# A change to a kernel

A Trainium2 kernel in raw Bass. Each change is traced through the code before it is run; then its result is given, and at the end why.

## The inputs

From the reference program:

~~~python
kernel_name = 'mk_adaln_d1_jaxref_r8_658952'
_drawn_inputs = setup_inputs
def setup_inputs(seed: int=0):
    np.random.seed(seed)
    _w = jnp.asarray
    def _L0_attn_setup():
        import jax, jax.numpy as jnp
        import numpy as np
        D = 128
        key = jax.random.key(seed)
        k0, k1, k2, k3 = jax.random.split(key, 4)
        x = jax.random.normal(k0, (4, 256, D), dtype=jnp.float32)
        Wk = jax.random.normal(k1, (D, D), dtype=jnp.float32) * 0.02
        Wq = jax.random.normal(k2, (D, D), dtype=jnp.float32) * 0.02
        Wv = jax.random.normal(k3, (D, D), dtype=jnp.float32) * 0.02
        return {'x': x, 'Wk': Wk, 'Wq': Wq, 'Wv': Wv}
    _L0_attn_in = _L0_attn_setup()
    def _L0_ffn_setup():
        import jax, jax.numpy as jnp
        import numpy as np
        B, S, H, E, K = (2, 128, 128, 8, 2)
        F = 4 * H
        key = jax.random.key(seed)
        ks = jax.random.split(key, 8)
        std = 0.02
        return {'x': jax.random.normal(ks[0], (B, S, H), jnp.float32), 'gate_w': jax.random.normal(ks[1], (E, H), jnp.float32) * (std / np.sqrt(H)), 'gate_bias': jnp.zeros((E,), jnp.float32), 'Wu': jax.random.normal(ks[2], (E, F, H), jnp.float32) * std, 'bu': jnp.zeros((E, F), jnp.float32), 'Wd': jax.random.normal(ks[3], (E, H, F), jnp.float32) * std, 'bd': jnp.zeros((E, H), jnp.float32), 'sWu': jax.random.normal(ks[4], (F, H), jnp.float32) * std, 'sbu': jnp.zeros((F,), jnp.float32), 'sWd': jax.random.normal(ks[5], (H, F), jnp.float32) * std, 'sbd': jnp.zeros((H,), jnp.float32)}
    _L0_ffn_in = _L0_ffn_setup()
    _L0_c = _w((lambda *s: np.random.randn(*s).astype(np.float32) * 0.05)(2, 128))
    _L0_wmod = _w((lambda *s: np.random.randn(*s).astype(np.float32) * 0.05)(128, 6 * 128) * 128 ** (-0.5))
    _d = {'L0_attn_x': _L0_attn_in['x'], 'L0_attn_Wk': _L0_attn_in['Wk'], 'L0_attn_Wq': _L0_attn_in['Wq'], 'L0_attn_Wv': _L0_attn_in['Wv'], 'L0_ffn_gate_w': _L0_ffn_in['gate_w'], 'L0_ffn_gate_bias': _L0_ffn_in['gate_bias'], 'L0_ffn_Wu': _L0_ffn_in['Wu'], 'L0_ffn_bu': _L0_ffn_in['bu'], 'L0_ffn_Wd': _L0_ffn_in['Wd'], 'L0_ffn_bd': _L0_ffn_in['bd'], 'L0_ffn_sWu': _L0_ffn_in['sWu'], 'L0_ffn_sbu': _L0_ffn_in['sbu'], 'L0_ffn_sWd': _L0_ffn_in['sWd'], 'L0_ffn_sbd': _L0_ffn_in['sbd'], 'L0_c': _L0_c, 'L0_wmod': _L0_wmod}
    _x0 = _d['L0_attn_x']
    _d['L0_attn_x'] = jax.random.normal(jax.random.fold_in(jax.random.key(seed), 1), (2, 2048, 128), dtype=_x0.dtype)
    del _x0
    return _d
def setup_inputs(seed=0):
    import zlib
    import numpy as np
    out = dict(_drawn_inputs(seed))
    spreads = {'L0_ffn_gate_bias': (0.0, 0.352),
     'L0_ffn_bu': (0.0, 0.8),
     'L0_ffn_bd': (0.0, 0.467),
     'L0_ffn_sbu': (0.0, 0.8),
     'L0_ffn_sbd': (0.0, 2.0)}
    factors = {'L0_attn_Wk': 8.0,
     'L0_attn_Wq': 8.0,
     'L0_attn_Wv': 8.0,
     'L0_ffn_gate_w': 5.202,
     'L0_ffn_Wu': 6.016,
     'L0_ffn_Wd': 5.437,
     'L0_ffn_sWu': 8.0,
     'L0_ffn_sWd': 8.0,
     'L0_c': 2.695,
     'L0_wmod': 2.765}
    for name, (base, spread) in spreads.items():
        noise = np.random.default_rng([zlib.crc32(name.encode()), seed]).standard_normal(out[name].shape)
        drawn = base * np.exp(spread * noise) if base else spread * noise
        out[name] = jnp.asarray(drawn.astype(out[name].dtype))
    for name, factor in factors.items():
        out[name] = (out[name] * factor).astype(out[name].dtype)
    return out
~~~

## The kernel

This version passes the check below. Parts that the changes do not touch are left out, as marked.

~~~python
from contextlib import ExitStack
import concourse.bass as bass
from concourse import mybir
ALU = mybir.AluOpType
ACT = mybir.ActivationFunctionType
F32 = mybir.dt.float32
F32R = mybir.dt.float32r
AX_X = mybir.AxisListType.X
P = 128
BLOCK = 512
TPB = BLOCK // P
MASKED = -1.0e30
# ... lines 13 to 22 left out
def adaln_attention_moe(nc, x, Wk, Wq, Wv, gate_w, gate_bias, Wu, bu, Wd, bd, sWu, sbu, sWd, sbd, c, wmod, out):
    NB, SEQ, D = x.shape
    E, F, _ = Wu.shape
    assert D == P and SEQ % BLOCK == 0 and F % P == 0
    NT = SEQ // P
    NQ = SEQ // BLOCK
    TILES = NB * NT
    FC = F // P
    SLOTS = E + 1
    NBLK = NB * NQ
    SUM_LAG = 3
    SCALE = float(D) ** -0.5
    NPAIR = NT // 2
    PAIR = 2 * P
    ORDER = pair_order(NB, NPAIR)
# ... lines 38 to 40 left out
    def chunks(i):
        return range(TILE[i][1] // TPB + 1)
    def key_tiles(i, k):
        t = TILE[i][1]
        return TPB if k < t // TPB else t % TPB + 1
# ... lines 46 to 61 left out
    FIRST = [(TILE.index((b, q * TPB)), b, q) for b in range(NB) for q in range(NQ)]
    BLOCKS = [(b, q) for _, b, q in sorted(FIRST)]
    STARTS = []
    for first, b, q in sorted(FIRST, reverse=True):
        STARTS.insert(0, min([first - PROJECT_AHEAD] + [n - 2 for n in STARTS[:1]]))
    STARTS[1] = min(STARTS[1], STARTS[0] + 2)
    NUMBER = {block: n for n, block in enumerate(BLOCKS)}
    LAST_TILE = [TILE.index((b, q * TPB + TPB - 1)) for b, q in BLOCKS]
    QRING = 3
    assert all(LAST_TILE[n - QRING] < STARTS[n] + 1 + QK for n in range(QRING, len(BLOCKS)) for QK in (1,))
    def phase(i, lag):
        return STARTS.index(i - lag) if i - lag in STARTS else None
    FINISH = [(added_at(ORDER.index((b, 2 * q + 1))), b, q) for b in range(NB) for q in range(NQ)]
    DONE = [(b, q) for _, b, q in sorted(FINISH)]
# ... lines 76 to 87 stand in the diff
    assert DONE == [(b, q) for b in range(NB) for q in range(NQ)]
    Y_BANK = (4, 7)
    RING = 5
    ring = []
    for i in range(FIRST_STEP, STEPS):
        if phase(i, X_QK) is not None:
            ring += [("q", phase(i, X_QK), 0), ("k", phase(i, X_QK), 0)]
        if phase(i, X_V) is not None:
            ring += [("v", phase(i, X_V), 0)]
        if 0 <= i < NTILE:
            ring += [("s", i, k) for k in chunks(i)]
        if weights_in(i) is not None:
            ring += [("w", weights_in(i), j) for j in range(2)]
    SLOT = {item: n for n, item in enumerate(ring)}
    turn = []
    for i in range(FIRST_STEP, STEPS):
        if phase(i, X_T) is not None:
            turn.append(("x", phase(i, X_T), 0))
        if added_in(i) is not None:
            turn.append(("o", added_in(i), 0))
        if second(i, Y_GATE) is not None:
            turn.append(("g", second(i, Y_GATE), 0))
        if second(i, Y_T) is not None:
            turn.append(("y", second(i, Y_T), 0))
        if turned_in(i) is not None:
            turn += [("p", turned_in(i), k) for k in chunks(turned_in(i))]
    TURN = {item: n for n, item in enumerate(turn)}
    def on_act(c):
        return c % 2 == 0
    def act_turns(c):
        return sum(on_act(n) for n in range(c))
    def dve_turns(c):
# ... lines 120 to 127 stand in the diff
    w_dram = nc.dram_tensor("route_scratch", (NB, NT, E, P), F32, kind="Internal").ap()
    with ExitStack() as ctx:
        def sb(name, shape, dt=F32):
            return ctx.enter_context(nc.sbuf_tensor(name, shape, dt))
        def sem(name):
            return ctx.enter_context(nc.semaphore(name))
        bank = [ctx.enter_context(nc.psum_tensor(f"bank{i}", [P, BLOCK], F32)) for i in range(8)]
        ident = sb("ident", [P, P])
        ident_r = sb("ident_r", [P, P], F32R)
        mask = sb("mask", [P, P])
        mask_r = sb("mask_r", [P, P], F32R)
        rows = sb("rows", [P, P])
        cols = sb("cols", [P, ROWS])
# ... lines 141 to 146 stand in the diff
        wqkv_hi = sb("wqkv_hi", [P, 3 * P], F32R)
        wqkv_lo = sb("wqkv_lo", [P, 3 * P], F32R)
        x_sb = sb("x_sb", [P, TILES * P])
        ln_const = sb("ln_const", [P, 4, TPB])
        EPS, MINUS_HALF, THREE_HALVES = range(3)
        stats = sb("stats", [P, 2, TPB, 6])
        moments = sb("moments", [P, 2, TPB, 2])
        ln_work = sb("ln_work", [P, 2, 4, TPB])
        rstd = sb("rstd", [P, 2, TPB])
        xn = sb("xn", [P, 2, BLOCK])
        xn2 = sb("xn2", [P, BLOCK])
        hT = sb("hT", [P, 2, BLOCK])
        hT_hi = sb("hT_hi", [P, 2, BLOCK], F32R)
        hT_lo = sb("hT_lo", [P, 2, BLOCK], F32R)
        h2T = sb("h2T", [P, BLOCK])
        h2_hi = sb("h2_hi", [P, TILES * P], F32R)
# ... lines 163 to 167 left out
        probsT = sb("probsT", [P, 2, NT * PAIR])
# ... lines 169 to 179 left out
        logits = sb("logits", [P, TILES * E])
        mod_raw = [bank[4][:, 0:6 * NB], bank[7][:, 0:6 * NB]]
        wmod_sb = probs[:, 0, 0:6 * P]
# ... lines 183 to 185 left out
        a_lo = kq_lo[:, 0:2 * FC * BLOCK].rearrange("p (u f) -> p u f", u=2)
        raw_up, raw_down = raw[:, 0, :, :], raw[:, 1, :, :]
        v_of = [v_sb[:, :], raw[:, :, :, :].rearrange("p j s f -> p (j s f)")]
        PCH = 2 * SEQ // BLOCK
        probs_at = probs[:, :, :].rearrange("p u (c k) -> p (u c) k", k=BLOCK)
        assert SEQ == FC * BLOCK and NT * PAIR == TILES * P and NB == 2
        acc = probsT[:, 0, :]
        w_bc = probsT[:, 1, :].rearrange("p (b t) -> p b t", b=NB)
        yw = xn
        accg = hT
        work = [v_sb[:, n * TILES * E:(n + 1) * TILES * E] for n in range(7)]
        score, tie, pick1, pick2 = (w.rearrange("p (n e) -> p n e", e=E) for w in work[0:4])
        weight = work[4]
# ... lines 199 to 204 stand in the diff
        pool_ready = sem("pool_ready")
        consts_r = sem("consts_r")
        rows_T, cols_ready = sem("rows_T"), sem("cols_ready")
        silu_exp, silu_ready, mod_mm, mods_ready = sem("silu_exp"), sem("silu_ready"), sem("mod_mm"), sem("mods_ready")
        dve_step = sem("dve_step")
        moments_ready, rstd_ready = sem("moments_ready"), sem("rstd_ready")
        pool_step = sem("pool_step")
        xn_ready, xT_done = sem("xn_ready"), sem("xT_done")
        h_hi_done, h_lo_done = sem("h_hi_done"), sem("h_lo_done")
        qk_done, v_mm, qk_hi_done, qk_lo_done, v_done = sem("qk_done"), sem("v_mm"), sem("qk_hi_done"), sem("qk_lo_done"), sem("v_done")
        score_done, neg_max_ready, exp_done = sem("score_done"), sem("neg_max_ready"), sem("exp_done")
# ... lines 216 to 222 stand in the diff
        a_hi_act = sem("a_hi_act")
        up_done, gelu_done, a_hi_done, a_lo_done = sem("up_done"), sem("gelu_done"), sem("a_hi_done"), sem("a_lo_done")
        START = 1
        down_done, yw_ready, acc_done = sem("down_done"), sem("yw_ready"), sem("acc_done")
        accg_ready, accT_done, out_ready, stored = sem("accg_ready"), sem("accT_done"), sem("out_ready"), sem("stored")
        x_tiles = x.rearrange("b (n p) d -> p b n d", p=P)
        out_tiles = out.rearrange("b (n p) d -> p b n d", p=P)
        x_view = x_sb[:, :].rearrange("p (b n d) -> p b n d", b=NB, n=NT)
        def tok(tile, n=1):
            return bass.ds(tile * P, n * P)
        def k_cols(n):
            b, q = BLOCKS[n]
            return slice(b * SEQ + q * BLOCK, b * SEQ + (q + 1) * BLOCK)
        def q_cols(n, tile=0, tiles=TPB):
            at = TILES * P + n % QRING * BLOCK + tile * P
            return slice(at, at + tiles * P)
        def mod(j, b):
            return mods[:, j * NB + b:j * NB + b + 1]
        block = ctx.enter_context(nc.Block())
        @block.sync
        def _(sync):
# ... lines 244 to 247 left out
            def load_x(n):
                b, q = BLOCKS[n]
                at = slice(q * TPB, (q + 1) * TPB)
# ... lines 251 to 258 left out
            sync.wait_ge(pv_done, NB * NPAIR)
            for s in (2, 3):
                load_raw(s, Wu[s - 1], Wd[s - 1])
            sync.wait_ge(weightT_ready, NB)
            sync.dma_start(w_dram.rearrange("b n e t -> (n e) b t"), weightT[:, :, :]).then_inc(weight_out, 16)
            sync.wait_ge(weight_out, 16)
            def load_weights_bc(s, e, b):
                sync.dma_start(w_bc[:, b, :].rearrange("p (n t) -> p n t", n=NT),
                               w_dram[b, :, e, :].rearrange("n (o t) -> o n t", o=1).broadcast_to([P, NT, P])
                               ).then_inc(w_bc_in[b], 16)
            for b in range(NB):
                load_weights_bc(1, 0, b)
            for s in range(2, SLOTS):
# ... lines 272 to 274 left out
                for b in range(NB):
                    sync.wait_ge(yw_ready, START + NBLK * (s - 1) + NQ * (b + 1))
                    load_weights_bc(s, s - 1, b)
            for n in range(NBLK):
                b, q = n // NQ, n % NQ
                sync.wait_ge(out_ready, n + 1)
                sync.dma_start(out_tiles[:, b, TPB * q:TPB * (q + 1), :],
                               x_view[:, b, TPB * q:TPB * (q + 1), :]).then_inc(stored, 16)
            sync.wait_ge(stored, 16 * NBLK)
        @block.gpsimd
        def _(pool):
            pool.sem_inc(acc_done, START)
            nc.gpsimd.memset(ident[:, :], 0.0).then_inc(pool_ready, 1)
            for n, value in ((EPS, LN_EPS), (MINUS_HALF, -0.5), (THREE_HALVES, 1.5)):
                last = nc.gpsimd.memset(ln_const[:, n, :], value)
            last.then_inc(pool_ready, 1)
            nc.gpsimd.memset(mask[:, :], 0.0).then_inc(pool_ready, 1)
            nc.gpsimd.iota(down_count[:, :], pattern=[[-1, E]], base=E, channel_multiplier=0,
                           allow_small_or_imprecise_dtypes=True).then_inc(pool_ready, 1)
            pool.wait_ge(pool_ready, 4)
            nc.gpsimd.affine_select(out=ident[:, :], in_=ident[:, :], compare_op=ALU.not_equal, fill=1.0, base=0,
# ... lines 296 to 299 left out
            def inverse_std(which):
                tt, k, var, r = nc.gpsimd.tensor_tensor, ln_const, moments[:, which, :, 1], rstd[:, which, :]
                v, guess, h, w = (ln_work[:, which, n, :] for n in range(4))
                turns[0] += 1
                pool.wait_ge(moments_ready, turns[0])
                tt(v, var, k[:, EPS, :], ALU.add).then_inc(pool_step, 1)
                pool.wait_ge(pool_step, own.next())
                tt(guess, v, k[:, MINUS_HALF, :], ALU.pow)
                tt(h, v, k[:, MINUS_HALF, :], ALU.mult).then_inc(pool_step, 1)
                pool.wait_ge(pool_step, own.next())
                tt(w, guess, guess, ALU.mult).then_inc(pool_step, 1)
                pool.wait_ge(pool_step, own.next())
                tt(w, w, h, ALU.mult).then_inc(pool_step, 1)
                pool.wait_ge(pool_step, own.next())
# ... lines 314 to 330 stand in the diff
                        u = s * NBLK + half * 2 + par
                        at = bass.ds(half * (2 * BLOCK) + par * BLOCK, BLOCK)
                        pool.wait_ge(yw_ready, START + u + 1)
                        pool.wait_ge(acc_done, START + u - NBLK)
                        nc.gpsimd.tensor_tensor(acc[:, at], acc[:, at], yw[:, par, :], ALU.add).then_inc(acc_done, 1)
        @block.tensor
        def _(pe):
            def transpose4(dst, src, n=TPB):
                for t in range(n):
                    last = nc.tensor.transpose(dst[:, t * P:(t + 1) * P], src[:, t * P:(t + 1) * P], ident[:, :])
                return last
            def three(dst, w_hi, w_lo, m_hi, m_lo, start, stop):
                nc.tensor.matmul(dst, w_hi, m_hi, start=start, stop=False)
                nc.tensor.matmul(dst, w_hi, m_lo, start=False, stop=False)
                return nc.tensor.matmul(dst, w_lo, m_hi, start=False, stop=stop)
            def weights_T(s, loads, dst=lambda j: bank[5 + j]):
                pe.wait_ge(raw_in[s % 2], 32 * loads)
                for j, src in ((0, raw_up), (1, raw_down)):
# ... lines 349 to 364 stand in the diff
                    kind, i, k = turn[n - 2]
                    if kind == "x":
                        pe.wait_ge(h_hi_done, i + 1)
                    elif kind == "o":
                        pe.wait_ge(x1_done, i + 1)
                    elif kind == "y":
                        pe.wait_ge(h2T_ready, i + 1)
                    elif kind == "g":
                        pe.wait_ge(logit_done, i + 1)
                    elif on_act(CHUNK[i] + k):
                        pe.wait_ge(pT_act, act_turns(CHUNK[i] + k) + 1)
                    else:
                        pe.wait_ge(pT_dve, dve_turns(CHUNK[i] + k) + 1)
                return bank[RING + n % 2]
            def wait_ring(item):
                n = SLOT[item]
                if n >= RING:
                    kind, i, k = ring[n - RING]
# ... lines 383 to 390 left out
                return bank[n % RING]
# ... lines 392 to 402 left out
            def project_v(n):
                w = slice(2 * P, 3 * P)
                dst = wait_ring(("v", n, 0))
                for t in range(TPB):
                    ts = slice(t * P, (t + 1) * P)
                    last = three(dst[:, ts], hT_hi[:, n % 2, ts], hT_lo[:, n % 2, ts], wqkv_hi[:, w],
                                 wqkv_lo[:, w], True, True)
                last.then_inc(v_mm, 1)
            def scores(i):
                b, t = TILE[i]
                n = NUMBER[b, t // TPB]
                pe.wait_ge(qk_lo_done, 2 * n + 2)
                q_at = q_cols(n, t % TPB, 1)
                for k in chunks(i):
# ... lines 417 to 420 left out
                    if k == t // TPB:
# ... lines 422 to 430 left out
            def pv(r, half):
# ... lines 432 to 440 left out
                for j in range(half * (p + 1), (half + 1) * (p + 1)):
                    lo = P if j == 2 * p + 1 else 0
                    mm = nc.tensor.matmul(bank[7][:, lo:PAIR], v_of[b][:, j * P:(j + 1) * P],
# ... lines 444 to 455 left out
            def gate(n):
                dst = wait_turn(("g", n, 0))
                pe.wait_ge(h2T_ready, n + 1)
                for t in range(TPB):
                    last = nc.tensor.matmul(dst[:, t * E:(t + 1) * E], h2T[:, t * P:(t + 1) * P],
                                            cols[:, ROW_GATE:ROW_GATE + E], start=True, stop=True)
                last.then_inc(gate_done, 1)
            def up(s, u, blk, at):
                for f in range(FC):
# ... lines 465 to 467 left out
                    three(bank[f][:, :], up_hi[:, s % 2, fs], up_lo[:, s % 2, fs], h2_hi[:, bass.ds(at, BLOCK)],
                          h2_lo[:, bass.ds(at, BLOCK)], True, True).then_inc(up_done, 1)
            def down(s, u, par):
                if not (isinstance(u, int) and u < 2):
                    pe.wait_ge(yw_ready, START + u - 1)
                for f in range(FC):
# ... lines 474 to 476 left out
                    mm = three(bank[Y_BANK[par]][:, :], down_hi[:, s % 2, fs], down_lo[:, s % 2, fs],
# ... lines 478 to 483 left out
                up(s, base + 1, 1, BLOCK)
                down(s, base, 0)
                if prefetch:
                    weights_T(s + 1, loads)
                with pe.Fori(1, NBLK // 2) as it:
                    up(s, base + it * 2, 0, it * (2 * BLOCK))
                    down(s, base + it * 2 - 1, 1)
                    up(s, base + it * 2 + 1, 1, it * (2 * BLOCK) + BLOCK)
                    down(s, base + it * 2, 0)
            def shared_unit(n):
                if n == 0:
                    pe.wait_ge(w_lo_done, 2)
                pe.wait_ge(h2_lo_done, n + 1)
# ... lines 497 to 504 stand in the diff
                    project_qk(phase(i, X_QK))
                if phase(i, X_V) is not None:
                    project_v(phase(i, X_V))
                if 0 <= i < NTILE:
                    scores(i)
                if added_in(i) is not None:
                    o_T(added_in(i))
                if second(i, Y_GATE) is not None:
                    gate(second(i, Y_GATE))
                if second(i, Y_T) is not None:
                    x2_T(second(i, Y_T))
                if pv_of(i):
# ... lines 517 to 526 stand in the diff
            for n in range(len(SHARED_AT), NBLK):
                shared_unit(n)
                if n == NBLK - 2:
                    pe.wait_ge(weight_ready, 1)
                    for b in range(NB):
                        last = nc.tensor.transpose(bank[6][:, b * P:(b + 1) * P],
                                                   weight[:, b * NT * E:(b + 1) * NT * E], ident[:, :])
                    last.then_inc(weightT_mm, 1)
            pe.wait_ge(weightT_ready, NB)
            with pe.Fori(0, (SLOTS - 3) // 2) as pair:
                for par in (1, 2):
                    n = pair * 2 + par
                    slot(par, n * NBLK, n, pair + 2, True)
            slot(SLOTS - 2, (SLOTS - 2) * NBLK, SLOTS - 2, (SLOTS - 1) // 2 + 1, True)
            def sum_T(n):
                pe.wait_ge(accg_ready, n + 1)
                if n >= 2:
                    pe.wait_ge(out_ready, n - 1)
                transpose4(bank[5 + n % 2], accg[:, n % 2, :]).then_inc(accT_done, 1)
            base = (SLOTS - 1) * NBLK
            pe.wait_ge(w_lo_done, 2 * SLOTS)
            for n in range(NBLK):
                up(SLOTS - 1, base + n, n % 2, n * BLOCK)
                down(SLOTS - 1 if n else SLOTS - 2, base + n - 1, (n - 1) % 2)
                if n >= SUM_LAG:
                    sum_T(n - SUM_LAG)
            down(SLOTS - 1, base + NBLK - 1, 1)
            for n in range(NBLK - SUM_LAG, NBLK):
# ... lines 555 to 564 stand in the diff
                act.dma_start(wmod_sb[:, at], wmod[:, at]).then_inc(wmod_in[part], 16)
            load_wmod(0)
            for j, w in enumerate((Wq, Wk, Wv)):
                act.dma_start(wqkv[:, j * P:(j + 1) * P], w).then_inc(qkv_in, 16)
            load_wmod(1)
            act.dma_start(gate_b[:, :], gate_bias.rearrange("(o e) -> o e", o=1).broadcast_to([P, E])
                          ).then_inc(gate_b_in, 16)
            def weights_hi(s, n_slot, src=lambda j: bank[5 + j]):
# ... lines 573 to 580 stand in the diff
                if n >= 2:
                    act.wait_ge(h_lo_done, n - 1)
                    act.wait_ge(v_mm, n - 1)
                if n == 0:
                    act.wait_ge(mods_ready, 1)
                src = bank[RING + TURN[("x", n, 0)] % 2]
                nc.scalar.activation(hT[:, n % 2, :], src[:, :], ACT.Identity, bias=mod(SA, b), scale=mod(CA, b))
                nc.scalar.activation(hT_hi[:, n % 2, :], src[:, :], ACT.Identity, bias=mod(SA, b),
                                     scale=mod(CA, b)).then_inc(h_hi_done, 1)
            def qk_high(n):
                act.wait_ge(qk_done, 2 * n + 1)
                if n >= QRING:
                    act.wait_ge(score_done, CHUNK[LAST_TILE[n - QRING] + 1])
                nc.scalar.activation(kq_hi[:, q_cols(n)], bank[SLOT["q", n, 0] % RING][:, :], ACT.Copy,
                                     scale=SCALE).then_inc(qk_hi_done, 1)
                act.wait_ge(qk_done, 2 * n + 2)
                nc.scalar.copy(kq_hi[:, k_cols(n)], bank[SLOT["k", n, 0] % RING][:, :]).then_inc(qk_hi_done, 1)
            def v_out(n):
                b, q = BLOCKS[n]
                act.wait_ge(v_mm, n + 1)
                nc.scalar.copy(v_of[b][:, q * BLOCK:(q + 1) * BLOCK],
                               bank[SLOT["v", n, 0] % RING][:, :]).then_inc(v_done, 1)
            def exps(i, k):
# ... lines 604 to 609 left out
                nc.scalar.activation(probs_at[:, c % PCH, 0:n], bank[SLOT["s", i, k] % RING][:, 0:n], ACT.Exp,
                                     bias=neg_max[:, i:i + 1],
                                     accum_out=exp_sum[:, i, k:k + 1]).then_inc(exp_done, 1)
            def probs_out(i, k):
                c = CHUNK[i] + k
                act.wait_ge(pT_done, c + 1)
                if i >= 4:
                    act.wait_ge(pv_done, i // 2 - 1)
                n = key_tiles(i, k)
                at = i % 2 * P
                dst = probsT[:, i // 2 % 2, :].rearrange("p (j t) -> p j t", t=PAIR)
                src = bank[RING + TURN["p", i, k] % 2][:, 0:n * P].rearrange("p (j t) -> p j t", t=P)
                nc.scalar.copy(dst[:, TPB * k:TPB * k + n, at:at + P], src).then_inc(pT_act, 1)
            def o_out(r):
                act.wait_ge(pv_done, r + 1)
                if r == 0:
                    act.wait_ge(mods_ready, 2)
                if r >= 2:
                    act.wait_ge(oTT_done, r - 1)
# ... lines 629 to 640 stand in the diff
                    act.wait_ge(up_done, FC * u + f + 1)
                    if f % 2 == 0 and not (isinstance(u, int) and u < 2):
                        act.wait_ge(a_lo_done, 2 * u + f // 2 - 3)
                    nc.scalar.activation(a_sb[:, par, f * BLOCK:(f + 1) * BLOCK], bank[f][:, :], ACT.Gelu,
                                         bias=bias_now[:, s % 2, f:f + 1]).then_inc(gelu_done, 1)
            def shared_unit(n):
                gelus(0, n, n % 2)
                if n >= 2:
                    act.wait_ge(down_done, n - 1)
                act.wait_ge(gelu_done, FC * (n + 1))
                nc.scalar.copy(a_hi[:, n % 2, 2 * BLOCK:4 * BLOCK], a_sb[:, n % 2, 2 * BLOCK:4 * BLOCK]).then_inc(a_hi_act, 1)
            for i in range(FIRST_STEP, STEPS):
                if phase(i, X_T) is not None:
                    h_hi(phase(i, X_T))
                if phase(i, X_QK) is not None:
                    qk_high(phase(i, X_QK))
                if phase(i, X_V) is not None:
                    v_out(phase(i, X_V))
                if added_in(i) is not None:
                    o_out(added_in(i))
                if second(i, Y_T) is not None:
                    h2(second(i, Y_T))
                t = turned_in(i)
                for k in range(NQ + EXP_LEAD):
                    if 0 <= i < NTILE and k in chunks(i):
                        exps(i, k)
                    if t is not None and k - EXP_LEAD in chunks(t) and on_act(CHUNK[t] + k - EXP_LEAD):
                        probs_out(t, k - EXP_LEAD)
                s = weights_in(i)
                if s is not None:
                    weights_hi(s, s, lambda j: bank[SLOT["w", s, j] % RING])
                if i in SHARED_AT:
                    shared_unit(SHARED_AT.index(i))
            act.wait_ge(logit_done, NBLK)
            nc.scalar.activation(work[0], logits[:, :], ACT.Exp, scale=-1.0).then_inc(sig_exp, 1)
# ... lines 676 to 691 left out
            def scale_sum(n):
# ... lines 693 to 695 left out
                nc.scalar.activation(accg[:, n % 2, :], acc[:, n * BLOCK:(n + 1) * BLOCK], ACT.Copy,
                                     scale=mod(GB, n // NQ)).then_inc(accg_ready, 1)
# ... lines 698 to 702 left out
            for n in range(NBLK - SUM_LAG, NBLK):
                scale_sum(n)
        @block.vector
        def _(dve):
            dve.sem_inc(yw_ready, START)
            def weights_lo(s, n_slot, src=lambda j: bank[5 + j]):
                nc.vector.tensor_copy(bias_now[:, s % 2, :], cols[:, bass.ds(n_slot * FC + ROW_BU, FC)])
                for j, hi, lo in ((0, up_hi, up_lo), (1, down_hi, down_lo)):
                    dve.wait_ge(w_hi_done, 2 * n_slot + j + 1)
                    nc.vector.tensor_tensor(lo[:, s % 2, :], src(j)[:, :], hi[:, s % 2, :].bitcast(F32),
                                            ALU.subtract).then_inc(w_lo_done, 1)
            step = Steps()
            dve.wait_ge(pool_ready, 6)
# ... lines 716 to 730 stand in the diff
                dve.wait_ge(consts_r, 2)
                nc.vector.tensor_tensor(wqkv_lo[:, :], wqkv[:, :], wqkv_hi[:, :].bitcast(F32), ALU.subtract).then_inc(consts_r, 1)
            def shift_and_scale(src, shift, scale):
                nc.vector.tensor_copy(mods[:, shift * NB:(shift + 1) * NB], src[:, shift * NB:(shift + 1) * NB])
                return nc.vector.tensor_scalar(mods[:, scale * NB:(scale + 1) * NB], src[:, scale * NB:(scale + 1) * NB],
                                               1.0, None, ALU.add)
            def first_mods():
                dve.wait_ge(mod_mm, 1)
                shift_and_scale(mod_raw[0], SA, CA).then_inc(mods_ready, 1)
            def other_mods():
                dve.wait_ge(mod_mm, 2)
                shift_and_scale(mod_raw[1], SB, CB)
                assert (GA, GB) == (2, 5)
                gates, raw_gates = (ap.rearrange("p (g j b) -> p g j b", g=2, b=NB)[:, :, GA, :] for ap in (mods[:, :], mod_raw[1]))
                nc.vector.tensor_scalar(gsign[:, :, :], raw_gates, 0.0, 2.0, ALU.is_ge, ALU.mult).then_inc(dve_step, 1)
# ... lines 746 to 748 left out
                nc.vector.tensor_tensor(gates, gsign[:, :, :], raw_gates, ALU.mult).then_inc(dve_step, 1)
                dve.wait_ge(dve_step, step.next())
                nc.vector.scalar_tensor_tensor(out=gates, in0=gates, scalar=0.25, in1=gsign[:, :, :],
                                               op0=ALU.max, op1=ALU.mult).then_inc(mods_ready, 1)
# ... lines 753 to 756 left out
            def take_statistics(which, b, q):
                for t in range(TPB):
                    last = nc.vector.bn_stats(stats[:, which, t, :], x_sb[:, tok(b * NT + q * TPB + t)])
                pending["stats", which] = signal(last)
            def take_moments(which):
                dve.wait_ge(dve_step, pending.pop(("stats", which)))
                for t in range(TPB):
                    last = nc.vector.bn_aggr(moments[:, which, t, :], stats[:, which, t, :])
                last.then_inc(moments_ready, 1)
                turns[0] += 1
                pending["rstd", which] = turns[0]
            def normalise(dst, which, b, q):
                dve.wait_ge(rstd_ready, pending.pop(("rstd", which)))
                for t in range(TPB):
                    last = nc.vector.tensor_scalar(dst[:, t * P:(t + 1) * P], x_sb[:, tok(b * NT + q * TPB + t)],
                                                   moments[:, which, t, 0:1], rstd[:, which, t:t + 1],
                                                   ALU.subtract, ALU.mult)
                return last
# ... lines 775 to 787 left out
            def qk_low(n):
                at = q_cols(n)
                dve.wait_ge(qk_hi_done, 2 * n + 1)
                nc.vector.scalar_tensor_tensor(out=kq_lo[:, at], in0=bank[SLOT["q", n, 0] % RING][:, :], scalar=SCALE,
                                               in1=kq_hi[:, at].bitcast(F32), op0=ALU.mult,
# ... lines 793 to 795 left out
                nc.vector.tensor_tensor(kq_lo[:, at], bank[SLOT["k", n, 0] % RING][:, :],
                                        kq_hi[:, at].bitcast(F32), ALU.subtract).then_inc(qk_lo_done, 1)
            def row_max(i):
                many = len(chunks(i)) > 1
                for k in chunks(i):
# ... lines 801 to 803 left out
                    last = nc.vector.tensor_reduce(dst, bank[SLOT["s", i, k] % RING][:, 0:n], AX_X, ALU.max,
                                                   negate=not many)
                if many:
                    dve.wait_ge(dve_step, signal(last))
                    last = nc.vector.tensor_reduce(neg_max[:, i:i + 1], chunk_max[:, i % 2, 0:len(chunks(i))], AX_X,
                                                   ALU.max, negate=True)
                last.then_inc(neg_max_ready, 1)
            def probs_out(i, k):
# ... lines 812 to 818 left out
                src = bank[RING + TURN["p", i, k] % 2][:, 0:n * P].rearrange("p (j t) -> p j t", t=P)
                nc.vector.tensor_copy(dst[:, TPB * k:TPB * k + n, at:at + P], src).then_inc(pT_dve, 1)
            def residual(r):
# ... lines 822 to 824 left out
                src = bank[RING + TURN["o", r, 0] % 2]
                for t in range(2):
                    at = tok(b * NT + 2 * p + t)
                    last = nc.vector.scalar_tensor_tensor(out=x_sb[:, at], in0=src[:, t * P:(t + 1) * P],
                                                          scalar=row_inv[:, t:t + 1], in1=x_sb[:, at],
                                                          op0=ALU.mult, op1=ALU.add)
                last.then_inc(x1_done, 1)
            def x2_statistics(n):
                b, q = DONE[n]
                dve.wait_ge(x1_done, ORDER.index((b, 2 * q + 1)) + 1)
                take_statistics(1, b, q)
            def x2_norm(n):
                if n >= 1:
                    dve.wait_ge(x2T_done, n)
                normalise(xn2[:, :], 1, *DONE[n]).then_inc(x2n_ready, 1)
# ... lines 840 to 846 stand in the diff
                b, q = DONE[n]
                dve.wait_ge(gate_done, n + 1)
                if n == 0:
                    dve.wait_ge(gate_b_in, 16)
                at = slice((b * NQ + q) * TPB * E, (b * NQ + q + 1) * TPB * E)
                nc.vector.tensor_tensor(logits[:, at].rearrange("p (n e) -> p n e", e=E),
                                        bank[RING + TURN["g", n, 0] % 2][:, 0:TPB * E].rearrange("p (n e) -> p n e", e=E),
                                        gate_b[:, :].rearrange("p (o e) -> p o e", o=1).broadcast_to([P, TPB, E]),
                                        ALU.add).then_inc(logit_done, 1)
            def per_expert(ap):
                return ap.rearrange("p (n o) -> p n o", o=1).broadcast_to([P, TILES, E])
            count = down_count[:, :].rearrange("p (o e) -> p o e", o=1).broadcast_to([P, TILES, E])
            def route_scores():
# ... lines 860 to 864 left out
            def route_pick(n, pick):
# ... lines 866 to 870 left out
                nc.vector.tensor_tensor(tie, tie, count, ALU.mult).then_inc(dve_step, 1)
# ... lines 872 to 876 left out
                if n == 0:
                    nc.vector.scalar_tensor_tensor(out=score, in0=pick, scalar=-4.0, in1=score, op0=ALU.mult,
                                                   op1=ALU.add).then_inc(dve_step, 1)
                    dve.wait_ge(dve_step, step.next())
            def route_weights():
# ... lines 882 to 887 left out
                for n in range(2):
                    last = nc.vector.tensor_tensor(best[:, n, :], best[:, n, :], best[:, 3, :], ALU.mult)
                last.then_inc(dve_step, 1)
                dve.wait_ge(dve_step, step.next())
                for n, pick in enumerate((pick1, pick2)):
                    last = nc.vector.tensor_tensor(pick, pick, per_expert(best[:, n, :]), ALU.mult)
                last.then_inc(dve_step, 1)
                dve.wait_ge(dve_step, step.next())
                nc.vector.tensor_tensor(weight.rearrange("p (n e) -> p n e", e=E), pick1, pick2,
# ... lines 897 to 911 left out
            def weigh(u, par, blk, n_slot, shared):
                dve.wait_ge(down_done, u + 1)
                bias = cols[:, bass.ds(n_slot + ROW_BD, 1)]
                if shared:
                    nc.vector.tensor_scalar(acc[:, bass.ds(blk * BLOCK, BLOCK)], bank[Y_BANK[par]][:, :], bias, 0.1,
                                            ALU.add, ALU.mult).then_inc(yw_ready, 1)
                else:
# ... lines 919 to 921 left out
                    nc.vector.scalar_tensor_tensor(out=yw[:, par, :], in0=bank[Y_BANK[par]][:, :], scalar=bias, in1=w,
                                                   op0=ALU.add, op1=ALU.mult).then_inc(yw_ready, 1)
# ... lines 924 to 941 left out
            for i in range(FIRST_STEP, STEPS):
                r = added_in(i)
                if r is not None:
                    dve.wait_ge(exp_done, CHUNK[2 * r + 2])
                    pending["sum"] = signal(nc.vector.reduce_sum(row_sum[:, :], exp_sum[:, 2 * r:2 * r + 2, 0:len(chunks(2 * r))], AX_X))
                if phase(i, X_NORM) is not None:
                    x_norm(phase(i, X_NORM))
                if phase(i, X_T) is not None:
                    h_low(phase(i, X_T))
                if phase(i, X_QK) is not None:
                    qk_low(phase(i, X_QK))
                if second(i, Y_NORM) is not None:
                    x2_norm(second(i, Y_NORM))
                if 0 <= i < NTILE:
                    row_max(i)
                if r is not None:
                    dve.wait_ge(dve_step, pending.pop("sum"))
                    pending["inv"] = signal(nc.vector.reciprocal(row_inv[:, :], row_sum[:, :]))
                if phase(i, X_STATS) is not None:
                    x_statistics(phase(i, X_STATS))
                if r is not None:
                    residual(r)
                if second(i, Y_STATS) is not None:
                    x2_statistics(second(i, Y_STATS))
                if phase(i, X_STATS) is not None:
                    take_moments(0)
                if second(i, Y_GATE) is not None:
                    h2_low(second(i, Y_GATE))
                    logits_out(second(i, Y_GATE))
                t = turned_in(i)
                if t is not None:
                    for k in chunks(t):
                        if not on_act(CHUNK[t] + k):
                            probs_out(t, k)
# ... lines 976 to 986 stand in the diff
                    other_mods()
                if i in SHARED_AT:
                    shared_unit(SHARED_AT.index(i))
            for n in range(len(SHARED_AT), NBLK):
                shared_unit(n)
                if n == len(SHARED_AT):
                    route_scores()
                    route_pick(0, pick1)
                elif n == len(SHARED_AT) + 1:
                    route_pick(1, pick2)
                    route_weights()
            dve.wait_ge(weightT_mm, 1)
            for b in range(NB):
                nc.vector.tensor_copy(weightT[:, b, :], bank[6][:, b * P:(b + 1) * P]).then_inc(weightT_ready, 1)
# ... lines 1001 to 1004 left out
            def add_sum(n):
                dve.wait_ge(accT_done, n + 1)
                at = slice(n * BLOCK, (n + 1) * BLOCK)
                nc.vector.tensor_tensor(x_sb[:, at], bank[5 + n % 2][:, :], x_sb[:, at], ALU.add).then_inc(out_ready, 1)
# ... lines 1009 to 1037 left out
~~~

## The check

Each version is built for the chip and then run in the instruction-level simulator with its race detector on. The run must end, and the outputs must be finite and agree with the reference within bounds. A version can fail by a data race, a semaphore race, a deadlock, NaN or inf, wrong values, a read of memory that it has not written, or a refusal by the build. The simulator fills memory that was never written with NaN and refuses most reads of bytes that still belong to an earlier tile.

## Change 1, to the kernel above

~~~diff
--- before.py
+++ after.py
@@ -76,12 +76,12 @@
     DONE_AT = [at for at, _, _ in sorted(FINISH)]
     def second(i, lag):
         return DONE_AT.index(i - lag) if i - lag in DONE_AT else None
-    FIRST_STEP = min(0, STARTS[0] - 2)
-    STEPS = DONE_AT[-1] + 4
-    X_STATS, X_NORM, X_T, X_QK, X_V = -2, -1, 0, 1, 2
-    Y_STATS, Y_NORM, Y_T, Y_GATE = 0, 1, 2, 3
+    FIRST_STEP = STARTS[0] - 3
+    STEPS = DONE_AT[-1] + 5
+    X_STATS, X_NORM, X_T, X_QK, X_V = -3, -1, 0, 1, 2
+    Y_STATS, Y_NORM, Y_T, Y_GATE = 0, 2, 3, 4
     def weights_in(i):
-        return {FIRST_STEP + 1: 0, WEIGHTS_1: 1}.get(i)
+        return {STARTS[0] - 1: 0, WEIGHTS_1: 1}.get(i)
     WEIGHTS_1 = 3
     assert WEIGHTS_1 < STARTS[BLOCKS.index((1, 0))] + X_V
     SHARED_AT = [NTILE + TURN_LAG, DONE_AT[-1], DONE_AT[-1] + Y_NORM, DONE_AT[-1] + Y_T]
@@ -120,8 +120,7 @@
         return c - act_turns(c)
     ROW_BU, ROW_BD = 0, SLOTS * FC
     ROW_GATE = ROW_BD + SLOTS
-    ROW_C = ROW_GATE + E
-    ROWS = ROW_C + NB
+    ROWS = ROW_GATE + E
     assert ROWS <= P
     SA, CA, GA, SB, CB, GB = range(6)
     MOD_PART = [slice(0, 2), slice(2, 6)]
@@ -141,6 +140,7 @@
         gate_b = sb("gate_b", [P, E])
         down_count = sb("down_count", [P, E])
         silu = sb("silu", [P, 4, NB])
+        c_cols = sb("c_cols", [P, NB])
         mods = sb("mods", [P, 6 * NB])
         bias_now = sb("bias_now", [P, 2, FC])
         gsign = sb("gsign", [P, 2, NB])
@@ -199,6 +199,7 @@
         weightT = work[5].rearrange("p (b t) -> p b t", b=NB)
         best = work[6][:, 0:4 * TILES].rearrange("p (k n) -> p k n", k=4)
         x_in = [sem(f"x_in{n}") for n in range(NBLK)]
+        c_in = sem("c_in")
         rows_in, qkv_in, gate_b_in = sem("rows_in"), sem("qkv_in"), sem("gate_b_in")
         wmod_in = [sem("wmod_in0"), sem("wmod_in1")]
         raw_in = [sem("raw_in0"), sem("raw_in1")]
@@ -216,7 +217,7 @@
         pT_done, pT_act, pT_dve = sem("pT_done"), sem("pT_act"), sem("pT_dve")
         pv_done, oT_ready, oTT_done, x1_done = sem("pv_done"), sem("oT_ready"), sem("oTT_done"), sem("x1_done")
         x2n_ready, x2T_done, h2T_ready = sem("x2n_ready"), sem("x2T_done"), sem("h2T_ready")
-        h2_hi_done, h2_lo_done, gate_done, logit_done = sem("h2_hi_done"), sem("h2_lo_done"), sem("gate_done"), sem("logit_done")
+        h2_lo_done, gate_done, logit_done = sem("h2_lo_done"), sem("gate_done"), sem("logit_done")
         sig_exp, weight_ready, weightT_mm, weightT_ready, weight_out = sem("sig_exp"), sem("weight_ready"), sem("weightT_mm"), sem("weightT_ready"), sem("weight_out")
         w_bc_in = [sem("w_bc_in0"), sem("w_bc_in1")]
         wT_done, w_hi_done, w_lo_done = sem("wT_done"), sem("w_hi_done"), sem("w_lo_done")
@@ -314,17 +315,11 @@
                 tt(w, w, k[:, THREE_HALVES, :], ALU.add).then_inc(pool_step, 1)
                 pool.wait_ge(pool_step, own.next())
                 tt(r, w, guess, ALU.mult).then_inc(rstd_ready, 1)
-            def h2_high(n):
-                b, q = DONE[n]
-                pool.wait_ge(h2T_ready, n + 1)
-                nc.gpsimd.tensor_copy(h2_hi[:, tok(b * NT + q * TPB, TPB)], h2T[:, :]).then_inc(h2_hi_done, 1)
             for i in range(FIRST_STEP, STEPS):
                 if phase(i, X_STATS) is not None:
                     inverse_std(0)
                 if second(i, Y_STATS) is not None:
                     inverse_std(1)
-                if second(i, Y_GATE) is not None:
-                    h2_high(second(i, Y_GATE))
             with pool.Fori(1, SLOTS) as s:
                 with pool.Fori(0, NQ) as half:
                     for par in range(2):
@@ -349,16 +344,15 @@
                     transpose4(dst(j), src[:, s % 2, :], FC).then_inc(wT_done, 1)
             def rows_to_columns():
                 pe.wait_ge(pool_ready, 6)
-                pe.wait_ge(rows_in, 16 * 6)
-                nc.tensor.transpose(bank[7][:, 0:ROWS], rows[0:ROWS, :], ident[0:ROWS, 0:ROWS]).then_inc(rows_T, 1)
-            def modulation():
+                pe.wait_ge(rows_in, 16 * 5)
+                nc.tensor.transpose(bank[3][:, 0:ROWS], rows[0:ROWS, :], ident[0:ROWS, 0:ROWS]).then_inc(rows_T, 1)
+            def modulation(part):
                 pe.wait_ge(silu_ready, 1)
-                for part in range(2):
-                    pe.wait_ge(wmod_in[part], 16)
-                    for j in range(6)[MOD_PART[part]]:
-                        last = nc.tensor.matmul(mod_raw[part][:, j * NB:(j + 1) * NB], wmod_sb[:, j * P:(j + 1) * P],
-                                                silu[:, 3, :], start=True, stop=True)
-                    last.then_inc(mod_mm, 1)
+                pe.wait_ge(wmod_in[part], 16)
+                for j in range(6)[MOD_PART[part]]:
+                    last = nc.tensor.matmul(mod_raw[part][:, j * NB:(j + 1) * NB], wmod_sb[:, j * P:(j + 1) * P],
+                                            silu[:, 3, :], start=True, stop=True)
+                last.then_inc(mod_mm, 1)
             def wait_turn(item):
                 n = TURN[item]
                 if n >= 2:
@@ -497,8 +491,11 @@
                 up(0, n, n % 2, n * BLOCK)
                 if n > 0:
                     down(0, n - 1, (n - 1) % 2)
-            rows_to_columns()
             for i in range(FIRST_STEP, STEPS):
+                if i == FIRST_STEP:
+                    modulation(0)
+                if i == STARTS[0]:
+                    rows_to_columns()
                 if phase(i, X_T) is not None:
                     x_T(phase(i, X_T))
                 if phase(i, X_QK) is not None:
@@ -517,10 +514,10 @@
                     pv(*pv_of(i))
                 if turned_in(i) is not None:
                     probs_T(turned_in(i))
+                if i == STARTS[0]:
+                    modulation(1)
                 if weights_in(i) is not None:
                     weights_T(weights_in(i), 1, lambda j: wait_ring(("w", weights_in(i), j)))
-                if i == STARTS[0]:
-                    modulation()
                 if i in SHARED_AT:
                     shared_unit(SHARED_AT.index(i))
             pe.wait_ge(logit_done, NBLK)
@@ -555,10 +552,11 @@
                 sum_T(n)
         @block.scalar
         def _(act):
+            act.dma_start(c_cols[:, :], c.rearrange("b d -> d b"), allow_slow_non_contiguous=True).then_inc(c_in, 16)
             for at, src in ((ROW_BU, sbu.rearrange("(c f) -> c f", f=P)),
                             (ROW_BU + FC, bu.rearrange("e (c f) -> (e c) f", f=P)),
                             (ROW_BD, sbd.rearrange("(o h) -> o h", o=1)),
-                            (ROW_BD + 1, bd), (ROW_GATE, gate_w), (ROW_C, c)):
+                            (ROW_BD + 1, bd), (ROW_GATE, gate_w)):
                 act.dma_start(rows[at:at + src.shape[0], :], src).then_inc(rows_in, 16)
             def load_wmod(part):
                 at = slice(MOD_PART[part].start * P, MOD_PART[part].stop * P)
@@ -573,8 +571,8 @@
                 for j, dst in ((0, up_hi), (1, down_hi)):
                     act.wait_ge(wT_done, 2 * n_slot + j + 1)
                     nc.scalar.copy(dst[:, s % 2, :], src(j)[:, :]).then_inc(w_hi_done, 1)
-            act.wait_ge(cols_ready, 1)
-            nc.scalar.activation(silu[:, 0, :], cols[:, ROW_C:ROW_C + NB], ACT.Exp, scale=-1.0).then_inc(silu_exp, 1)
+            act.wait_ge(c_in, 16)
+            nc.scalar.activation(silu[:, 0, :], c_cols[:, :], ACT.Exp, scale=-1.0).then_inc(silu_exp, 1)
             def h_hi(n):
                 b = BLOCKS[n][0]
                 act.wait_ge(xT_done, n + 1)
@@ -629,12 +627,14 @@
                 nc.scalar.activation(oT[:, r % 2, :], bank[7][:, 0:PAIR], ACT.Copy,
                                      scale=mod(GA, ORDER[r][0])).then_inc(oT_ready, 1)
             def h2(n):
-                b = DONE[n][0]
+                b, q = DONE[n]
                 act.wait_ge(x2T_done, n + 1)
                 if n >= 1:
                     act.wait_ge(gate_done, n)
                     act.wait_ge(h2_lo_done, n)
-                nc.scalar.activation(h2T[:, :], bank[RING + TURN["y", n, 0] % 2][:, :], ACT.Identity,
+                src = bank[RING + TURN["y", n, 0] % 2]
+                nc.scalar.activation(h2T[:, :], src[:, :], ACT.Identity, bias=mod(SB, b), scale=mod(CB, b))
+                nc.scalar.activation(h2_hi[:, tok(b * NT + q * TPB, TPB)], src[:, :], ACT.Identity,
                                      bias=mod(SB, b), scale=mod(CB, b)).then_inc(h2T_ready, 1)
             def gelus(s, u, par):
                 for f in range(FC):
@@ -716,15 +716,16 @@
             nc.vector.tensor_copy(ident_r[:, :], ident[:, :]).then_inc(consts_r, 1)
             nc.vector.tensor_copy(mask_r[:, :], mask[:, :])
             def silu_of_c():
-                dve.wait_ge(rows_T, 1)
-                nc.vector.tensor_copy(cols[:, :], bank[7][:, 0:ROWS]).then_inc(cols_ready, 1)
                 dve.wait_ge(silu_exp, 1)
                 nc.vector.tensor_scalar(silu[:, 1, :], silu[:, 0, :], 1.0, None, ALU.add).then_inc(dve_step, 1)
                 dve.wait_ge(dve_step, step.next())
                 nc.vector.reciprocal(silu[:, 2, :], silu[:, 1, :]).then_inc(dve_step, 1)
                 dve.wait_ge(dve_step, step.next())
+                nc.vector.tensor_tensor(silu[:, 3, :], silu[:, 2, :], c_cols[:, :], ALU.mult).then_inc(silu_ready, 1)
+            def columns():
+                dve.wait_ge(rows_T, 1)
+                nc.vector.tensor_copy(cols[:, :], bank[3][:, 0:ROWS]).then_inc(cols_ready, 1)
                 dve.wait_ge(cols_ready, 1)
-                nc.vector.tensor_tensor(silu[:, 3, :], silu[:, 2, :], cols[:, ROW_C:ROW_C + NB], ALU.mult).then_inc(silu_ready, 1)
             def projection_weights():
                 dve.wait_ge(qkv_in, 48)
                 nc.vector.tensor_copy(wqkv_hi[:, :], wqkv[:, :]).then_inc(consts_r, 1)
@@ -840,7 +841,7 @@
             def h2_low(n):
                 b, q = DONE[n]
                 at = tok(b * NT + q * TPB, TPB)
-                dve.wait_ge(h2_hi_done, n + 1)
+                dve.wait_ge(h2T_ready, n + 1)
                 nc.vector.tensor_tensor(h2_lo[:, at], h2T[:, :], h2_hi[:, at].bitcast(F32),
                                         ALU.subtract).then_inc(h2_lo_done, 1)
             def logits_out(n):
@@ -976,11 +977,12 @@
                 if second(i, Y_STATS) is not None:
                     take_moments(1)
                 s = weights_in(i)
+                if s == 0:
+                    columns()
                 if s is not None:
                     weights_lo(s, s, lambda j: bank[SLOT["w", s, j] % RING])
-                if i == STARTS[0] - 2:
+                if i == STARTS[0] - 3:
                     silu_of_c()
-                if i == STARTS[0] - 1:
                     projection_weights()
                     first_mods()
                 if i == STARTS[0]:
~~~

### Trace

1. The hunks in order.
   - Lags: FIRST_STEP, STEPS, X_STATS, Y_NORM, Y_T, Y_GATE, and the key of `weights_in`.
   - ROW_C dropped; ROWS = ROW_GATE + E.
   - New buffer `c_cols`, new semaphore `c_in`; semaphore `h2_hi_done` removed.
   - Pool: `h2_high` removed.
   - PE: the rows transpose moves to bank 3 with rows_in 16*5; `modulation(part)` is split between FIRST_STEP and STARTS[0]; `rows_to_columns` moves into the loop.
   - ACT: a transposing load of c; silu from `c_cols`; `h2` also writes `h2_hi`.
   - DVE: `silu_of_c` and `columns` separated; `h2_low` waits `h2T_ready`; the setup calls move to step S-3 and `columns` to S-1, with S = STARTS[0].

2. Row counts. SLOTS = 9, FC = 4, so ROW_BD = 36, ROW_GATE = 45, ROWS = 53. The loads are sbu, bu, sbd, bd, gate_w: five, 80 increments, matching `16 * 5`. Rows 0..52 are all written: 4 + 32 + 1 + 8 + 8. The transpose reads exactly `rows[0:ROWS, :]`. No unwritten row.

3. c path. `c.rearrange("b d -> d b")` gives [128, 2], matching `c_cols`; partitions are dim 0 of the SBUF side and the strided side is DRAM. The strided last dim is slow, and the call passes the flag for it. ACT waits c_in 16, then Exp with `silu_exp`; DVE waits `silu_exp` before reading `c_cols`, so the load is ordered for both readers. `c_cols` adds 8 bytes and `cols` loses 8.

4. Does PE use `ident` before it is ready? `rows_to_columns`, holder of `pe.wait_ge(pool_ready, 6)`, now runs at S, while `weights_T(0)` transposes with `ident` at S-1 and waits only raw_in. But `modulation(0)` at S-3 waits `silu_ready`, which DVE raises after its own `dve.wait_ge(pool_ready, 6)`. The order is transitive, so the moved wait leaves no gap.

5. Start-up, each engine by hand.
   - S-3: DVE takes statistics and moments of block 0, then silu, then `projection_weights`, then `first_mods`, which waits mod_mm 1. PE's first act is `modulation(0)`, needing silu_ready (raised before) and wmod_in[0].
   - S-1: PE transposes weights 0 into ring slots 0 and 1, with no ring wait. DVE does x_norm(0), statistics of block 1, then `columns` waiting rows_T 1. PE reaches `rows_to_columns` at S after its weights transposes; nothing between waits for DVE. DVE proceeds to `weights_lo`, whose w_hi_done comes from ACT after wT_done.
   - S: PE `x_T` needs xn, written at S-1; `modulation(1)` gives mod_mm 2 for DVE's `other_mods`.
   No cycle appears.

6. Bank 3: can a ring user meet the rows transpose? The ring is w0 at slots 0 and 1, then q0, k0 at S+1 in slots 2 and 3. k0 writes bank 3 with products reading hT_lo of block 0. The waits in `project_qk` are left out, but that operand comes from DVE `h_low(0)` at S, after `columns` and its completed wait on cols_ready. Bank 4 holds `mod_raw[0]`, read by DVE at S-3; v0 at slot 4 comes later by the same chain. Bank 7 holds only part 1, read at S before any pv. PSUM use is ordered.

7. Readers of `cols`. ACT lost its cols_ready wait, and now reads `c_cols`. DVE's `weights_lo(0)` follows its cols_ready wait. PE `gate(0)` reads ROW_GATE after h2T_ready; that hangs on x2T_done, then x2n_ready, issued by DVE long after `columns`. Ordered.

8. `wmod_sb` aliases `probs`. The part 1 matmuls at S read it; the first exps need a score maximum that DVE takes after `other_mods`, which waited mod_mm 2. The load itself precedes all. No overwrite.

9. Lag 2 between statistics and normalising, with a single moments and rstd buffer per kind: can a second block overwrite the first? STARTS are at least 2 apart, STARTS[1] being exactly S+2. At S-1 both x_norm(0) and x_statistics(1) occur; the DVE loop runs `x_norm` first and `take_moments(0)` later. normalise pops ("rstd", 0) before it is reset. Pool writes rstd for block 1 only after the new moments_ready. Correct at the tightest spacing.

10. Same for Y: norm at D+2, spacing of DONE_AT set by `added_at`, whose lines are left out. Each pair consists of two tiles and tiles come one per step, and pv takes two halves per pair, so additions are expected 2 apart. At spacing 2, `x2_norm` precedes `x2_statistics` in the step. The printed lines show no closer spacing.

11. Pool turns: inverse_std(0), then (1), per step; DVE does take_moments(0), then (1). The counts agree.

12. `h2` on ACT. Both activations read the same turn bank; the increment is on the second, and the Trainium skill calls the ACT queue strict FIFO. `wait_turn` for "y" waits h2T_ready, so both reads are covered. `h2_hi` is F32R, made as hT_hi is. `h2_low` waits h2T_ready n+1, then subtracts. PE's `shared_unit` waits h2_lo_done before `up`. h2T is rewritten only after gate_done n and h2_lo_done n: h2(n) at D_n+3 is at least D_{n-1}+5, while gate and h2_low of n-1 sit at D_{n-1}+4. No stall.

13. Turn order: list x, o, g, y, p matches PE's x_T, o_T, gate, x2_T, probs_T. If p follows g and y in one step, it waits for logits_out, which DVE does before its probs_out; for y it waits for ACT `h2`, before ACT's probs_out. No loop.

14. End: STEPS = D+5 covers gate at D+4. SHARED_AT becomes T, D, D+2, D+3 for units 0..3. PE issues x2_T(7) at D+3 before unit 3; unit 2 needs h2_lo_done 3, long met. Banks 0..3, 4 and 7 are free of scores and pv then, and the last turns use 5 and 6. gate(7) and h2_low(7) at D+4 follow unit 3 on each engine and need nothing later.

15. Weighing. The riskiest new accesses are PE's early use of `ident`, closed by silu_ready behind DVE's pool_ready 6, and the single moments buffer at lag 2, closed by `take_moments` first waiting on `dve_step` for the statistics, which DVE issues after `x_norm`. The residual doubt is the unseen `added_at` spacing. The forecast is a pass.

Verdict before the run: it passes the check (chance of passing: 84 in 100).

### Result

The version passed the check.

## Why change 1 passed

A near version failed with a data race:

~~~text
RaceCondition: Single-core race (core 0)
READ(cols) without proper synchronization with prior op WRITE(cols) which is DVE instruction #30, but this READ is only synchronized with DVE instructions through #25.
Prior Instruction I-4191 : DVE TensorCopy wait:S[rows_T]>=1 out=[dt.float32@cols_set:[[53, 128], [1, 53]]] in=[dt.float32@bank3_set:[[512, 128], [1, 53]]]  update:S[cols_ready]++1
Current Instruction I-4192 : DVE TensorCopy out=[dt.float32@bias_now_set:[[8, 128], [1, 4]]] in=[dt.float32@cols_set:[[53, 128], [1, 4]]] 
~~~

From that version to this one:

~~~diff
--- before.py
+++ after.py
@@ -726,4 +726,5 @@
                 dve.wait_ge(rows_T, 1)
                 nc.vector.tensor_copy(cols[:, :], bank[3][:, 0:ROWS]).then_inc(cols_ready, 1)
+                dve.wait_ge(cols_ready, 1)
             def projection_weights():
                 dve.wait_ge(qkv_in, 48)
~~~

The change moves the copy into `cols`, which now reads `bank[3]` in place of `bank[7]`, to `columns()`, which runs when `s == 0`, directly before `weights_lo`. The first instruction of `weights_lo` is `nc.vector.tensor_copy(bias_now[:, s % 2, :], cols[...])`, on the same engine. No other wait stands between writer and reader. `dve.wait_ge(cols_ready, 1)`, at the end of `columns()`, holds the reader until the copy has completed.

The near version differs by that one line. Its message names I-4191, the `cols` write that increments `cols_ready`, and I-4192, the `bias_now` copy with no wait, "only synchronized with DVE instructions through #25" while the write is #30.

The rule comes from the message and from the Vector engine page of the Trainium skill: program order and the DRAIN do not make a same-engine read after write safe; a semaphore does. In the kernel before the change, the same wait stood in `silu_of_c`, before its read of `cols`, and so also covered the later `weights_lo`.

The other moves hold too. `weights_T(0)` uses `ident` after `modulation(0)` has waited `silu_ready`, which DVE raises behind `pool_ready` 6. Whether the near version would return stale values on a chip was not run.

The trace in hindsight. The forecast was right. Step 7 decided the place the near run exposes: "`weights_lo(0)` follows its cols_ready wait". Step 15 ranked `ident` and the moments buffer as riskier and did not return to this wait. Recounted: 4 + 32 + 1 + 8 + 8 = 53 rows, as the message's `[53, 128]` shows, and 5 loads give 80. Steps 10 and 12 rest on the unprinted `added_at` spacing; step 6 on the left-out lines of `project_qk`, and step 14 states without a trace that the banks are free. The pass settles these doubts for the simulator only.

To carry over. When a copy is moved next to its first reader on the Vector engine, check that a wait that covers the copy, or an explicit drain, stands between them, because the old wait may have served a different reader.
